# A change to a kernel

A Trainium2 kernel in Tile for eight cores. Each change is traced through the code before it is run; then its result is given, and at the end why.

## The inputs

From the reference program:

~~~python
kernel_name = 'mk_adaln_d1_jaxref_r8_09cd5b'
_drawn_inputs = setup_float32
def setup_float32(seed: int=0):
    np.random.seed(seed)
    _w = jnp.asarray
    def _L0_attn_setup():
        import jax, jax.numpy as jnp
        import numpy as np
        D = 128
        key = jax.random.key(0)
        ks = jax.random.split(key, 7)
        s = 1.0 / np.sqrt(D)
        return {'x': jax.random.normal(ks[0], (4, 256, D), dtype=jnp.float32), 'Wq': jax.random.uniform(ks[1], (D, D), jnp.float32, -s, s), 'bq': jax.random.uniform(ks[2], (D,), jnp.float32, -s, s), 'Wk': jax.random.uniform(ks[3], (D, D), jnp.float32, -s, s), 'bk': jax.random.uniform(ks[4], (D,), jnp.float32, -s, s), 'Wv': jax.random.uniform(ks[5], (D, D), jnp.float32, -s, s), 'bv': jax.random.uniform(ks[6], (D,), jnp.float32, -s, s)}
    _L0_attn_in = _L0_attn_setup()
    def _L0_ffn_setup():
        import jax, jax.numpy as jnp
        import numpy as np
        EMBED_DIM = 128
        HIDDEN_DIM = 512
        NUM_EXPERTS = 8
        TOP_K = 2
        key = jax.random.key(0)
        ks = jax.random.split(key, 4)
        std1 = float(np.sqrt(2.0 / EMBED_DIM))
        std2 = float(np.sqrt(2.0 / HIDDEN_DIM))
        x = jax.random.normal(ks[0], (1, 256, EMBED_DIM), dtype=jnp.float32)
        w_router = jax.random.normal(ks[1], (EMBED_DIM, NUM_EXPERTS), dtype=jnp.float32) * 0.02
        w1 = jax.random.normal(ks[2], (NUM_EXPERTS, EMBED_DIM, HIDDEN_DIM), dtype=jnp.float32) * std1
        b1 = jnp.zeros((NUM_EXPERTS, HIDDEN_DIM), dtype=jnp.float32)
        w2 = jax.random.normal(ks[3], (NUM_EXPERTS, HIDDEN_DIM, EMBED_DIM), dtype=jnp.float32) * std2
        b2 = jnp.zeros((NUM_EXPERTS, EMBED_DIM), dtype=jnp.float32)
        return {'x': x, 'w_router': w_router, 'w1': w1, 'b1': b1, 'w2': w2, 'b2': b2}
    _L0_ffn_in = _L0_ffn_setup()
    _L0_c = _w((lambda *s: np.random.randn(*s).astype(np.float32) * 0.05)(4, 128))
    _L0_wmod = _w((lambda *s: np.random.randn(*s).astype(np.float32) * 0.05)(128, 6 * 128) * 128 ** (-0.5))
    _d = {'L0_attn_x': _L0_attn_in['x'], 'L0_attn_Wq': _L0_attn_in['Wq'], 'L0_attn_bq': _L0_attn_in['bq'], 'L0_attn_Wk': _L0_attn_in['Wk'], 'L0_attn_bk': _L0_attn_in['bk'], 'L0_attn_Wv': _L0_attn_in['Wv'], 'L0_attn_bv': _L0_attn_in['bv'], 'L0_ffn_w_router': _L0_ffn_in['w_router'], 'L0_ffn_w1': _L0_ffn_in['w1'], 'L0_ffn_b1': _L0_ffn_in['b1'], 'L0_ffn_w2': _L0_ffn_in['w2'], 'L0_ffn_b2': _L0_ffn_in['b2'], 'L0_c': _L0_c, 'L0_wmod': _L0_wmod}
    _x0 = _d['L0_attn_x']
    _d['L0_attn_x'] = jax.random.normal(jax.random.fold_in(jax.random.key(0), 1), (4, 1024, 128), dtype=_x0.dtype)
    del _x0
    return _d
def setup_float32(seed=0):
    import zlib
    import numpy as np
    out = dict(_drawn_inputs(seed))
    spreads = {'L0_ffn_b1': (0.0, 0.8), 'L0_ffn_b2': (0.0, 0.8)}
    factors = {'L0_attn_bq': 3.924, 'L0_attn_bk': 8.0, 'L0_attn_bv': 3.66}
    for name, (base, spread) in spreads.items():
        noise = np.random.default_rng([zlib.crc32(name.encode()), seed]).standard_normal(out[name].shape)
        drawn = base * np.exp(spread * noise) if base else spread * noise
        out[name] = jnp.asarray(drawn.astype(out[name].dtype))
    for name, factor in factors.items():
        out[name] = (out[name] * factor).astype(out[name].dtype)
    return out
def setup_inputs():
    return {k: jnp.asarray(v).astype(jnp.bfloat16) for k, v in setup_float32(0).items()}
~~~

## The kernel

This version passes the check below.

~~~python
from contextlib import ExitStack
import concourse.bass as bass
from concourse import mybir
from concourse.libnrt import (
    PhysicalAddress,
    get_dma_mask_from_physical,
    logical_to_physical_core_id,
)
ACT = mybir.ActivationFunctionType
ALU = mybir.AluOpType
AX = mybir.AxisListType
BF16 = mybir.dt.bfloat16
F32 = mybir.dt.float32
U32 = mybir.dt.uint32
P = 128
D = 128
E = 8
H = 512
NC = 8
T = 4
ARMS = 256
PAIRS = ((0, 2), (2, 2))
Q = 64
A = 16
PIECES = 3
NT = 2 * T
NEAR = 4
def input_shard_spec():
    batch = ("core_a", "core_b")
    return {
        "L0_attn_x": (batch, None, None),
        "L0_c": (batch, None),
    }
def _send_plan(arm):
    rank = arm.logical % NC
    node = arm.node_id_4
    base = arm.logical - rank
    phys = [logical_to_physical_core_id(base + r, node, trn_type="TRN2") for r in range(NC)]
    masks = [get_dma_mask_from_physical(phys[r], phys[0]) for r in range(NC)]
    return rank, PhysicalAddress.from_phys(phys[0], node_id=node), masks
def kernel(tc, ins, outs):
    nc = tc.nc
    out = outs[0]
    x = ins["L0_attn_x"]
    ET = mybir.EngineType
    with ExitStack() as ctx:
        const = ctx.enter_context(tc.sbuf_pool(name="const", bufs=1))
        work = ctx.enter_context(tc.sbuf_pool(name="work", bufs=2))
        gpool = ctx.enter_context(tc.sbuf_pool(name="gpool", bufs=6))
        psT = ctx.enter_context(tc.psum_pool(name="psT", bufs=2))
        psM = ctx.enter_context(tc.psum_pool(name="psM", bufs=2))
        def big():
            return psS.tile([P, 1024], F32, name="big", tag="big")
        def stt(dtype=F32):
            return psT.tile([P, 512], dtype, name="stt", tag="stt")
        def mid(dtype=F32):
            return psM.tile([P, 512], dtype, name="mid", tag="mid")
        front = ExitStack()
        attn = ExitStack()
        ps1 = front.enter_context(tc.psum_pool(name="ps1", bufs=1))
        ps_t = [ps1.tile([P, 512], BF16, name=f"ps_t{g}", tag=f"t{g}") for g in range(3)]
        ps_x = mid()
        ps_g = ps1.tile([P, 512], F32, name="ps_g")
        whole = [const.tile([P, n, 2 * D], BF16, name=f"every{i}") for i, n in enumerate((NC, 4, 4))]
        for ev in whole:
            nc.vector.memset(ev[:].bitcast(U32), 0)
        every = [ev[:] for ev in whole]
        with tc.manual_schedule():
            junk = const.tile([P, 512], BF16, name="junk")
            nc.gpsimd.memset(junk[:], 0.5)
            ident = const.tile([P, P], BF16, name="ident")
            nc.gpsimd.memset(ident[:], 1.0)
            nc.gpsimd.affine_select(
                out=ident[:], in_=ident[:], compare_op=ALU.is_equal, fill=0.0, base=0,
                pattern=[[-1, P]], channel_multiplier=1,
            )
            epst = const.tile([P, 1], F32, name="epst")
            nc.gpsimd.memset(epst[:], 1e-5)
            one4 = const.tile([P, 4], F32, name="one4")
            nc.gpsimd.memset(one4[:, 0:4:2], 0.0)
            nc.gpsimd.memset(one4[:, 1:4:2], 1.0)
            unfold = const.tile([P, P], BF16, name="unfold")
            nc.gpsimd.tensor_copy(out=unfold[:], in_=ident[:])
            nc.gpsimd.memset(unfold[0:1, :], -1.0)
            nc.gpsimd.memset(unfold[:, 0:1], 0.0)
            ones0 = const.tile([P, P], BF16, name="ones0")
            nc.gpsimd.memset(ones0[:], 0.0)
            nc.gpsimd.memset(ones0[:, 0:1], 1.0)
            e0 = const.tile([1, P], BF16, name="e0")
            nc.gpsimd.memset(e0[:], 0.0)
            nc.gpsimd.memset(e0[:, 0:1], 1.0)
            xn = const.tile([P, NT, D], BF16, name="xn")
            nc.gpsimd.memset(xn[:, :, 0:1], 1.0)
            gqk = const.tile([P, D], BF16, name="gqk")
            nc.gpsimd.memset(gqk[:, 0:1], 0.0)
            eidx = const.tile([P, E], F32, name="eidx")
            nc.gpsimd.iota(eidx[:], pattern=[[1, E]], base=0, channel_multiplier=0,
                           allow_small_or_imprecise_dtypes=True)
            tmask = const.tile([P, T], F32, name="tmask")
            nc.gpsimd.memset(tmask[:], 1.0)
            for base, sign in ((0, 1), (E - 1, -1)):
                nc.gpsimd.affine_select(
                    out=tmask[:], in_=tmask[:], compare_op=ALU.is_ge, fill=0.0, base=base,
                    pattern=[[-E * sign, T]], channel_multiplier=sign,
                )
            mhalf = const.tile([P, 2], F32, name="mhalf")
            nc.gpsimd.memset(mhalf[:], -0.5)
            fix = const.tile([P, 2], F32, name="fix")
            nc.gpsimd.memset(fix[:, 0:1], 1.0)
            nc.gpsimd.memset(fix[:, 1:2], 0.0)
            nc.gpsimd.memset(fix[0:1, 0:1], 0.0)
            nc.gpsimd.memset(fix[0:1, 1:2], 1.0)
            vt = const.tile([P, NT, D + 1], BF16, name="vt")
            nc.gpsimd.memset(vt[:, :, D : D + 1], 1.0)
        cc = ctx.enter_context(
            tc.collective(replica_groups=[list(range(NC))], shared_outs=[ev[:] for ev in whole], sems=4)
        )
        recv = cc.sems
        with tc.manual_schedule():
            nc.scalar.preload_act_table_set("natural_log_exp_and_others")
            xs = const.tile([P, 2, T, D], BF16, name="xs")
            x_v = x.rearrange("b (h p j) d -> (b p) h j d", h=2, p=P, j=T)
            nc.sync.dma_start(out=xs[:, 0], in_=x_v[:, 0])
            nc.scalar.dma_start(out=xs[:, 1], in_=x_v[:, 1])
            ccol = const.tile([P, 1], BF16, name="ccol")
            nc.sync.dma_start(out=ccol[:], in_=ins["L0_c"].rearrange("b d -> d b"))
            wmod = const.tile([P, 6, D], BF16, name="wmod")
            nc.scalar.dma_start(out=wmod[:], in_=ins["L0_wmod"].rearrange("k (s d) -> k s d", s=6))
            wq = const.tile([P, D], BF16, name="wq")
            nc.sync.dma_start(out=wq[:], in_=ins["L0_attn_Wq"][:, :])
            wk = const.tile([P, D], BF16, name="wk")
            nc.scalar.dma_start(out=wk[:], in_=ins["L0_attn_Wk"][:, :])
            wv = const.tile([P, D], BF16, name="wv")
            nc.sync.dma_start(out=wv[:], in_=ins["L0_attn_Wv"][:, :])
            bq = const.tile([P, 1], BF16, name="bq")
            nc.sync.dma_start(out=bq[:], in_=ins["L0_attn_bq"].rearrange("(d o) -> d o", o=1))
            bv = const.tile([1, D], BF16, name="bv")
            nc.sync.dma_start(out=bv[:], in_=ins["L0_attn_bv"].rearrange("(o d) -> o d", o=1))
            half_pe = nc.tensor.partition_id() % 2
            w1 = const.tile([P, E, P, 4], BF16, name="w1")
            w2 = const.tile([P, E, 4, D], BF16, name="w2")
            wr = const.tile([P, E], BF16, name="wr")
            b1 = const.tile([P, E, 4], BF16, name="b1")
            b1r = const.tile([1, 2, H], BF16, name="b1r")
            for g in range(0, E, 2):
                nc.sync.dma_start(
                    out=w1[:, g : g + 2],
                    in_=ins["L0_ffn_w1"][g : g + 2].rearrange("e d (p c) -> d e p c", p=P),
                )
                nc.sync.dma_start(
                    out=w2[:, g : g + 2],
                    in_=ins["L0_ffn_w2"][g : g + 2].rearrange("e (p c) d -> p e c d", p=P),
                )
                if g == 0:
                    nc.sync.dma_start(out=b1r[:], in_=ins["L0_ffn_b1"].rearrange("(o e) h -> o e h", o=1)[:, 0:2])
                    nc.sync.dma_start(out=wr[:], in_=ins["L0_ffn_w_router"][:, :])
                    nc.sync.dma_start(out=b1[:], in_=ins["L0_ffn_b1"].rearrange("e (p c) -> p e c", p=P))
                    rank_sp = nc.sync.partition_id()
                    half = rank_sp % 2
                    xo = const.tile([P, T, D], BF16, name="xo")
                    x_own = x[:, bass.ds(half * (T * P), T * P), :]
                    nc.sync.dma_start(
                        out=xo[:, 0:2], in_=x_own.rearrange("b (p j) d -> (b p) j d", p=P)[:, 0:2]
                    )
                    for j in range(2):
                        for h in range(2):
                            nc.sync.dma_start(
                                out=xo[j * Q : (j + 1) * Q, 2 + h],
                                in_=x_own.rearrange("o (a h b j) d -> (o b) a h j d", a=A, b=4, h=2)[:, :, h, 2 + j],
                            )
            ce = const.tile([P, 1], F32, name="ce")
            nc.scalar.activation(out=ce[:], in_=ccol[:], func=ACT.Exp, scale=-1.0)
            xt = xs[:].rearrange("p h j d -> p (h j) d")
            st = const.tile([P, NT, 6], F32, name="st")
            mv1 = const.tile([P, NT, 2], F32, name="mv1")
            rstd = const.tile([P, NT], F32, name="rstd")
            lnv = const.tile([P, NT], F32, name="lnv")
            scol = const.tile([P, 1], BF16, name="scol")
            def bn(t):
                nc.vector.bn_stats(out=st[:, t], in_=xt[:, t])
            def aggr(t):
                nc.vector.bn_aggr(out=mv1[:, t], in_=st[:, t])
            def inv_std(g):
                s = slice(g * 4, g * 4 + 4)
                nc.scalar.activation(out=lnv[:, s], in_=mv1[:, s, 1], func=ACT.Ln, bias=epst[:])
                nc.scalar.activation(out=rstd[:, s], in_=lnv[:, s], func=ACT.Exp, scale=-0.5)
            nmr3 = const.tile([P, 1], F32, name="nmr3")
            def warm(k, n=512, dst=None):
                dst = ps_x if dst is None else dst
                for _ in range(k):
                    nc.tensor.matmul(dst[:, 0:n], lhsT=junk[:, 0:P], rhs=junk[:, 0:n], start=True, stop=True)
            warm(6)
            ps_w = mid()
            ps_v = stt()
            mqk = const.tile([P, D], BF16, name="mqk")
            uq = const.tile([P, 1], F32, name="uq")
            wvT = const.tile([P, D], BF16, name="wvT")
            ps_m = stt()
            bn(0)
            for t in range(1, 5):
                bn(t)
                aggr(t - 1)
            inv_std(0)
            nc.vector.tensor_scalar(out=ce[:], in0=ce[:], scalar1=1.0, scalar2=None, op0=ALU.add)
            bn(5)
            aggr(4)
            nc.vector.reciprocal(out=ce[:], in_=ce[:])
            bn(6)
            aggr(5)
            nc.vector.tensor_tensor(out=scol[:], in0=ccol[:], in1=ce[:], op=ALU.mult)
            bn(7)
            aggr(6)
            nc.vector.scalar_tensor_tensor(
                out=nmr3[:], in0=mv1[:, 3, 0:1], scalar=-1.0, in1=rstd[:, 3:4], op0=ALU.mult, op1=ALU.mult
            )
            aggr(7)
            nc.tensor.matmul(ps_w[:, 0:128], lhsT=wq[:], rhs=wk[:], start=True, stop=True)
            for i, s in enumerate((0, 1, 3, 4)):
                nc.tensor.matmul(ps_m[:, i : i + 1], lhsT=wmod[:, s], rhs=scol[:], start=True, stop=True)
            for i, s in enumerate((2, 5)):
                nc.tensor.matmul(ps_g[:, i * D : i * D + D], lhsT=scol[:].to_broadcast([P, P]), rhs=wmod[:, s],
                                 start=True, stop=True)
            nc.tensor.matmul(ps_v[:, 0:128], lhsT=wv[:], rhs=ident[:], start=True, stop=True)
            nc.scalar.copy(out=mqk[:], in_=ps_w[:, 0:128])
            inv_std(1)
            warm(1)
            nc.tensor.matmul(ps_w[:, 128:129], lhsT=wk[:], rhs=bq[:], start=True, stop=True)
            nc.scalar.copy(out=uq[:], in_=ps_w[:, 128:129])
            modc = const.tile([P, 4], F32, name="modc")
            gsg = const.tile([P, 2, D], F32, name="gsg")
            gab = const.tile([P, 2, D], F32, name="gab")
            gate = const.tile([P, 2, D], F32, name="gate")
            def gate_op(step, i=0):
                raw = ps_g[:, i * D : i * D + D]
                if step == 0:
                    nc.vector.tensor_scalar(
                        out=gsg[:, i], in0=raw, scalar1=0.0, scalar2=-0.5, op0=ALU.is_ge, op1=ALU.add
                    )
                elif step == 1:
                    nc.vector.scalar_tensor_tensor(
                        out=gab[:, i], in0=raw, scalar=4.0, in1=gsg[:, i], op0=ALU.mult, op1=ALU.mult
                    )
                else:
                    nc.vector.scalar_tensor_tensor(
                        out=gate[:, i], in0=gab[:, i], scalar=0.5, in1=gsg[:, i], op0=ALU.max, op1=ALU.mult
                    )
            uT = const.tile([P, NT, P], BF16, name="uT")
            groups = ((0, 4), (4, 2), (6, 2))
            def xn_tile(t):
                if t == 3:
                    nc.scalar.activation(
                        out=xn[:, t, 1:D], in_=xt[:, t, 1:D], func=ACT.Identity, scale=rstd[:, t : t + 1],
                        bias=nmr3[:],
                    )
                else:
                    eng = nc.gpsimd if t == 7 else nc.vector
                    eng.tensor_scalar(
                        out=xn[:, t, 1:D], in0=xt[:, t, 1:D], scalar1=mv1[:, t, 0:1],
                        scalar2=rstd[:, t : t + 1], op0=ALU.subtract, op1=ALU.mult,
                    )
                g = 0 if t < 4 else (t - 4) // 2 + 1
                i = t - groups[g][0]
                nc.tensor.transpose(ps_t[g][:, i * P : (i + 1) * P], xn[:, t], ident[:])
            def untranspose(g):
                t0, n = groups[g]
                dst = uT[:, t0 : t0 + n]
                src = ps_t[g][:, 0 : n * P].rearrange("p (j t) -> p j t", j=n)
                if g < 2:
                    nc.scalar.copy(out=dst, in_=src)
                else:
                    nc.vector.tensor_copy(out=dst, in_=src)
            lmod = const.tile([P, P], BF16, name="lmod")
            nqk = const.tile([P, D], BF16, name="nqk")
            for t in range(8):
                xn_tile(t)
                if t == 0:
                    nc.vector.tensor_tensor(out=modc[:], in0=ps_m[:, 0:4], in1=one4[:], op=ALU.add)
                if t == 1:
                    nc.vector.tensor_scalar(
                        out=lmod[:, 1:P], in0=unfold[:, 1:P], scalar1=modc[:, 1:2], scalar2=None, op0=ALU.mult
                    )
                    nc.vector.tensor_copy(out=lmod[:, 0:1], in_=modc[:, 0:1])
                    nc.tensor.matmul(ps_m[:, 128:256], lhsT=mqk[:], rhs=lmod[:], start=True, stop=True)
                if t == 3:
                    nc.scalar.activation(
                        out=nqk[:, 0:1], in_=ps_m[:, 128:129], func=ACT.Identity, bias=uq[:]
                    )
                    nc.scalar.copy(out=nqk[:, 1:D], in_=ps_m[:, 129:256])
                    untranspose(0)
                if t == 4:
                    nc.tensor.matmul(ps_m[:, 257:384], lhsT=nqk[:], rhs=lmod[:, 1:P], start=True, stop=True)
                if t == 5:
                    untranspose(1)
                    nc.scalar.copy(out=wvT[:], in_=ps_v[:, 0:128])
                warm(1, 128)
            lmod2 = const.tile([P, P], BF16, name="lmod2")
            nc.gpsimd.tensor_scalar(
                out=lmod2[:, 1:P], in0=unfold[:, 1:P], scalar1=modc[:, 3:4], scalar2=None, op0=ALU.mult
            )
            nc.gpsimd.tensor_copy(out=lmod2[:, 0:1], in_=modc[:, 2:3])
            wrm = const.tile([P, 2, E], F32, name="wrm")
            wrs = const.tile([P, 2, 2, E], BF16, name="wrs")
            wrp = const.tile([P, 2, E], BF16, name="wrp")
            b1z = const.tile([P, E - 2, H], BF16, name="b1z")
            for i in (0, 4, 5):
                nc.gpsimd.memset(b1z[:, i].bitcast(U32), 0)
            nc.sync.dma_start(out=b1z[0:1], in_=ins["L0_ffn_b1"].rearrange("(o e) h -> o e h", o=1)[:, 2:8])
            b2 = const.tile([P, D], BF16, name="b2")
            nc.gpsimd.memset(b2[:].bitcast(U32), 0)
            nc.sync.dma_start(
                out=b2[0 : T * E],
                in_=ins["L0_ffn_b2"].rearrange("(o e) d -> o e d", o=1).to_broadcast([T, E, D]),
            )
            wtb = const.tile([P, P], BF16, name="wtb")
            nc.gpsimd.memset(wtb[:].bitcast(U32), 0)
            gate_op(0)
            nc.vector.tensor_copy(out=gqk[:, 1:D], in_=ps_m[:, 257:384])
            untranspose(2)
            uTf = uT[:].rearrange("p t q -> p (t q)")
            ps_q0, ps_q1 = mid(), mid()
            nc.tensor.matmul(ps_q0[:, 0:P], lhsT=gqk[:], rhs=uTf[:, bass.ds(half_pe * (T * P), P)],
                             start=True, stop=True)
            nc.tensor.matmul(ps_q1[:, 0:P], lhsT=gqk[:], rhs=uTf[:, bass.ds(half_pe * (T * P) + P, P)],
                             start=True, stop=True)
            for h in range(2):
                nc.tensor.matmul(
                    ps_q1[:, (1 + h) * P : (2 + h) * P], lhsT=gqk[:],
                    rhs=uTf[:, bass.ds(half_pe * (T * P) + 2 * P, 2 * P)].rearrange(
                        "p (j a h b) -> p h j b a", j=2, a=A, b=4
                    )[:, h],
                    start=True, stop=True,
                )
            nc.tensor.matmul(ps_v[:, 128:256], lhsT=lmod[:], rhs=wvT[:], start=True, stop=False)
            nc.tensor.matmul(ps_v[:, 128:256], lhsT=e0[:], rhs=bv[:], start=False, stop=True)
            qT = const.tile([P, T * P], BF16, name="qT")
            nc.vector.tensor_copy(out=qT[:, 0:P], in_=ps_q0[:, 0:P])
            gate_op(1)
            gate_op(2)
            nc.scalar.copy(out=qT[:, P:512], in_=ps_q1[:, 0 : 3 * P])
            nc.scalar.copy(out=gate[:, 1], in_=ps_g[:, D : 2 * D])
            x1 = const.tile([P, T, D], F32, name="x1")
            h2T = const.tile([P, T, P], BF16, name="h2T")
            u2T = const.tile([P, T, P], BF16, name="u2T")
            w1p = const.tile([P, 5, P, 4], BF16, name="w1p")
            pss, pTs, pso = {}, {}, {}
            s2 = const.tile([P, T, 9], F32, name="s2")
            nc.gpsimd.memset(s2[:, :, 6:8], 0.0)
            mv = const.tile([P, T, 2], F32, name="mv")
            xd = const.tile([P, T, D], F32, name="xd")
            dn = const.tile([P, T], F32, name="dn")
            r2 = const.tile([P, T], F32, name="r2")
            rs = const.tile([P, T], F32, name="rs")
            nmx = const.tile([P, T], BF16, name="nmx")
            def scores(t):
                ps_s = pss[t] = big()
                for g in range(2):
                    nc.tensor.matmul(
                        ps_s[:, g * 512 : (g + 1) * 512], lhsT=qT[:, t * P : (t + 1) * P],
                        rhs=uTf[:, g * 512 : (g + 1) * 512], start=True, stop=True,
                    )
                nc.vector.tensor_reduce(
                    out=nmx[:, t : t + 1], in_=ps_s[:], axis=AX.X, op=ALU.max, negate=True
                )
            def max_row(t):
                row = mid() if t < 2 else pss[t]
                nc.tensor.matmul(row[:, 0:P], lhsT=nmx[:, t : t + 1].to_broadcast([P, P]), rhs=ident[:],
                                 start=True, stop=True)
                nc.scalar.copy(out=qT[0:1, t * P : (t + 1) * P], in_=row[0:1, 0:P])
            pst = {}
            def scores_t(t, gs=(0, 1)):
                if t >= 2 and 0 in gs:
                    wide = big()
                    for g in range(2):
                        pst[t, g] = wide[:, g * 512 : (g + 1) * 512]
                for g in gs:
                    if t < 2:
                        pst[t, g] = stt()[:]
                    for k in range(4):
                        nc.tensor.matmul(pst[t, g][:, k * P : (k + 1) * P], lhsT=uT[:, g * 4 + k],
                                         rhs=qT[:, t * P : (t + 1) * P], start=True, stop=True)
            def exps(t, g):
                if g == 0:
                    pTs[t] = work.tile([P, NT, P], BF16, name="pT", tag="pT")
                nc.scalar.activation(
                    out=pTs[t][:, g * 4 : g * 4 + 4].rearrange("p t q -> p (t q)"), in_=pst[t, g], func=ACT.Exp
                )
            def attend(t, kts=range(NT)):
                if kts[0] == 0:
                    pso[t] = mid()
                ps_o = pso[t]
                for kt in kts:
                    nc.tensor.matmul(
                        ps_o[:, 0 : D + 1], lhsT=pTs[t][:, kt], rhs=vt[:, kt], start=(kt == 0), stop=(kt == NT - 1)
                    )
            def ln2(t, steps):
                c = slice(t, t + 1)
                for step in steps:
                    if step == "x":
                        nc.vector.scalar_tensor_tensor(
                            out=xd[:, t], in0=xo[:, t], scalar=pso[t][:, D : D + 1], in1=pso[t][:, 0:D],
                            op0=ALU.mult, op1=ALU.add,
                        )
                    elif step == "d":
                        nc.vector.tensor_copy(out=dn[:, c], in_=pso[t][:, D : D + 1])
                    elif step == "e":
                        nc.vector.scalar_tensor_tensor(
                            out=s2[:, t, 8:9], in0=dn[:, c], scalar=1e-5 * D, in1=dn[:, c], op0=ALU.mult, op1=ALU.mult
                        )
                    elif step == "s":
                        nc.vector.bn_stats(out=s2[:, t, 0:6], in_=xd[:, t])
                    elif step == "a":
                        nc.vector.bn_aggr(out=mv[:, t], in_=s2[:, t])
                        nc.gpsimd.tensor_tensor(out=r2[:, c], in0=mv[:, t, 1:2], in1=mhalf[:, 0:1], op=ALU.pow)
                    else:
                        xn2 = work.tile([P, D], BF16, name="xn2", tag="xn2")
                        nc.vector.tensor_scalar(
                            out=xn2[:], in0=xd[:, t], scalar1=mv[:, t, 0:1], scalar2=r2[:, c],
                            op0=ALU.subtract, op1=ALU.mult,
                        )
                        bank = stt()
                        ps_h[t] = bank[:, 0 : P // 2].bitcast(BF16)
                        ps_l[0] = bank[:, P : P + T * E]
                        nc.tensor.transpose(ps_h[t], xn2[:], ident[:])
            ps_h, ps_l = {}, [None]
            def ln2_out(t):
                nc.vector.tensor_scalar(
                    out=u2T[:, t], in0=ps_h[t],
                    scalar1=fix[:, 0:1], scalar2=fix[:, 1:2], op0=ALU.mult, op1=ALU.add,
                )
            def ln2_mod(t):
                nc.vector.tensor_scalar(
                    out=h2T[:, t], in0=ps_h[t],
                    scalar1=modc[:, 3:4], scalar2=modc[:, 2:3], op0=ALU.mult, op1=ALU.add,
                )
            FOLDED = (0, 1, 2, 6, 7)
            ps_f = {}
            w1pf = w1p[:].rearrange("p e h c -> p e (h c)")
            def fold_up(e, bank):
                ps_f[e] = bank[:, 0:512]
                biased = e == 2
                nc.tensor.matmul(ps_f[e], lhsT=lmod2[:], rhs=w1[:, e].rearrange("p h c -> p (h c)"),
                                 start=True, stop=not biased)
                if biased:
                    nc.tensor.matmul(ps_f[e], lhsT=ident[:], rhs=b1z[:, 0], start=False, stop=True)
            def fold_out(e):
                if e < 3:
                    nc.scalar.copy(out=w1pf[:, e], in_=ps_f[e])
                else:
                    nc.vector.tensor_tensor(out=w1pf[:, e - 3], in0=ps_f[e], in1=b1z[:, e - 2], op=ALU.add)
            def bias_up(e):
                nc.gpsimd.tensor_tensor(out=w1pf[0:1, e], in0=w1pf[0:1, e], in1=b1r[:, e], op=ALU.add)
            front.close()
            psS = attn.enter_context(tc.psum_pool(name="psS", bufs=2, reuse_waits="tile"))
            gbb = const.tile([P, D], BF16, name="gbb")
            b2g = const.tile([P, T, D], BF16, name="b2g")
            w2g = const.tile([P, E, 4, D], BF16, name="w2g")
            def gate_w2(e, cs=range(4)):
                for c in cs:
                    nc.gpsimd.tensor_tensor(out=w2g[:, e, c], in0=w2[:, e, c], in1=gbb[:], op=ALU.mult)
            wvg = const.tile([P, D], BF16, name="wvg")
            nc.vector.tensor_tensor(out=wvg[:], in0=ps_v[:, 128:256], in1=gate[:, 0], op=ALU.mult)
            scores(0)
            fold_up(0, mid())
            fold_out(0)
            scores(1)
            ps_vv = [stt() for _ in range(2)]
            for t in range(NT):
                nc.tensor.matmul(ps_vv[t // 4][:, (t % 4) * P : (t % 4 + 1) * P], lhsT=uT[:, t], rhs=wvg[:],
                                 start=True, stop=True)
            for g in range(2):
                if g == 1:
                    max_row(0)
                nc.scalar.copy(
                    out=vt[:, g * 4 : g * 4 + 4, 0:D], in_=ps_vv[g][:].rearrange("p (t d) -> p t d", t=4)
                )
            for i in range(2):
                nc.gpsimd.tensor_scalar(
                    out=wrm[:, i], in0=wr[:], scalar1=modc[:, 3 - i : 4 - i], scalar2=None, op0=ALU.mult
                )
            nc.gpsimd.tensor_copy(out=wrs[:, 0], in_=wrm[:])
            nc.gpsimd.tensor_tensor(out=wrs[:, 1], in0=wrm[:], in1=wrs[:, 0], op=ALU.subtract)
            nc.gpsimd.tensor_scalar(
                out=gsg[:, 1], in0=gate[:, 1], scalar1=0.0, scalar2=-0.5, op0=ALU.is_ge, op1=ALU.add
            )
            nc.gpsimd.tensor_tensor(out=gab[:, 1], in0=gate[:, 1], in1=gsg[:, 1], op=ALU.mult)
            nc.gpsimd.tensor_scalar(
                out=gab[:, 1], in0=gab[:, 1], scalar1=4.0, scalar2=0.5, op0=ALU.mult, op1=ALU.max
            )
            nc.gpsimd.tensor_tensor(out=gbb[:], in0=gab[:, 1], in1=gsg[:, 1], op=ALU.mult)
            gate_w2(0)
            bias_up(0)
            scores(2)
            scores_t(0)
            exps(0, 0)
            max_row(1)
            scores(3)
            exps(0, 1)
            scores_t(1, (0,))
            max_row(2)
            exps(1, 0)
            attend(0, range(4))
            scores_t(1, (1,))
            exps(1, 1)
            attend(0, range(4, NT))
            ps_r = pso[0][:, 256 : 256 + E]
            for k in range(4):
                nc.tensor.matmul(ps_r, lhsT=(unfold, ones0)[k // 2][:], rhs=wrs[:, k % 2, k // 2],
                                 start=(k == 0), stop=(k == 3))
            scores_t(2, (0,))
            max_row(3)
            scores_t(2, (1,))
            exps(2, 0)
            exps(2, 1)
            attend(1)
            scores_t(3)
            exps(3, 0)
            exps(3, 1)
            fold_up(1, big())
            fold_out(1)
            nc.scalar.preload_act_table_set("gelu_apprx_tanh_and_others")
            order = (
                "x0 d0 s0 y0 e0 a0 w0 y1 x1 d1 s1 e1 a1 w1 b1 P2 n0 p3 q3 n1 x2 d2 F2 g0 g1 s2 e2 a2 x3 d3"
            ).split()
            for step in order:
                k, t = step[0], int(step[1])
                if k == "y":
                    if t == 0:
                        nc.vector.tensor_copy(out=wrp[:, 0], in_=ps_r)
                    else:
                        nc.vector.tensor_tensor(out=wrp[:, 1], in0=ps_r, in1=wrp[:, 0], op=ALU.subtract)
                    continue
                if k == "b":
                    bias_up(t)
                    continue
                if k == "w":
                    gate_w2(1 + t // 4, (t % 4,))
                    continue
                if k in "Ppq":
                    attend(t, {"P": range(NT), "p": range(4), "q": range(4, NT)}[k])
                elif k == "F":
                    fold_up(t, mid())
                    fold_out(t)
                elif k == "g":
                    ln2_out(t)
                else:
                    ln2(t, k)
            mine = [const.tile([P, 2, D], BF16, name=f"mine{i}") for i in range(2)]
            acc = const.tile([P, T, D], F32, name="acc")
            h2f = h2T[:].rearrange("p t q -> p (t q)")
            gts = {}
            u2f = u2T[:].rearrange("p t q -> p (t q)")
            def gt_of(u):
                if u not in gts:
                    gts[u] = gpool.tile([P, 4, T * P], BF16, name="gt", tag="gt")
                return gts[u]
            def up_part(u, part):
                e, t0, n = u
                gt = gt_of(u)
                w = n * P
                if e in FOLDED:
                    ps = psF.tile([P, 1024], F32, name="up", tag="up")
                    for c in range(4):
                        nc.tensor.matmul(ps[:, c * w : (c + 1) * w], lhsT=w1p[:, FOLDED.index(e), :, c],
                                         rhs=u2f[:, t0 * P : t0 * P + w], start=True, stop=True)
                    nc.scalar.activation(
                        out=gt[:, :, 0:w], in_=ps[:, 0 : 4 * w].rearrange("p (c q) -> p c q", c=4),
                        func=ACT.Gelu_apprx_tanh,
                    )
                    return
                ps = psF.tile([P, 1024], F32, name="up", tag="up")
                for i in range(2):
                    c = part * 2 + i
                    nc.tensor.matmul(ps[:, i * 512 : (i + 1) * 512], lhsT=w1[:, e, :, c],
                                     rhs=h2f[:], start=True, stop=True)
                for i in range(2):
                    c = part * 2 + i
                    nc.scalar.activation(
                        out=gt[:, c], in_=ps[:, i * 512 : (i + 1) * 512], func=ACT.Gelu_apprx_tanh,
                        bias=b1[:, e, c : c + 1],
                    )
            ps2 = {}
            def down(u, ts):
                e, t0, n = u
                if u not in ps2:
                    if e < 3 and t0 > 0:
                        ps2[u] = ps2[e, 0, n][2:]
                    else:
                        bank = mid() if e in (0, 3, 5, 6) else stt()
                        ps2[u] = [bank[:, t * P : (t + 1) * P] for t in range(T)]
                order = [(t, c) for t in ts for c in range(4)]
                for t, c in order:
                    nc.tensor.matmul(
                        ps2[u][t], lhsT=gts[u][:, c, t * P : (t + 1) * P],
                        rhs=w2g[:, e, c], start=(c == 0), stop=(c == 3),
                    )
            def combine(u):
                e, t0, n = u
                for t in range(n):
                    tt = t0 + t
                    nc.vector.scalar_tensor_tensor(
                        out=mine[tt // 2][:, tt % 2] if e == E - 1 else acc[:, tt], in0=ps2[u][t],
                        scalar=wt[:, tt, e : e + 1], in1=(x1 if e == 0 else acc)[:, tt],
                        op0=ALU.mult, op1=ALU.add,
                    )
            units = [(e, t0, n) for t0, n in PAIRS for e in (0, 1, 2)]
            units += [(e, 0, T) for e in (3, 4, 5)]
            tail = [(6, 0, 2), (7, 0, 2), (6, 2, 2)]
            units += tail
            attn.close()
            psF = ctx.enter_context(tc.psum_pool(name="psF", bufs=2, reuse_waits="tile"))
            slots = []
            for u in units:
                slots += [(u, 0)] if u[0] in FOLDED else [(u, 0), (u, 1)]
            up_part(*slots[0])
            up_part(*slots[1])
            fold_up(6, mid())
            ln2(3, "s")
            ln2(3, "e")
            ln2(3, "a")
            ln2(2, "n")
            ln2_mod(0)
            ln2_mod(1)
            up_part(*slots[2])
            ln2(3, "n")
            ln2_out(2)
            ln2_mod(2)
            ln2_out(3)
            down(units[0], (0, 1))
            for t in range(T):
                for i in range(2):
                    nc.tensor.matmul(ps_l[0][:, t * E : (t + 1) * E], lhsT=u2T[:, t], rhs=wrp[:, i],
                                     start=(i == 0), stop=(i == 1))
            nc.vector.reciprocal(out=rs[:], in_=dn[:])
            gate_w2(1, (2, 3))
            gate_w2(2)
            for t in range(T):
                nc.gpsimd.tensor_scalar(
                    out=x1[:, t], in0=xd[:, t], scalar1=rs[:, t : t + 1], scalar2=None, op0=ALU.mult
                )
            for e in range(3, 8):
                gate_w2(e)
                if e == 4:
                    nc.gpsimd.tensor_tensor(out=b2[:], in0=b2[:], in1=gbb[:], op=ALU.mult)
                    for t in range(T):
                        nc.gpsimd.tensor_scalar(
                            out=b2g[:, t], in0=b2[:], scalar1=tmask[:, t : t + 1], scalar2=None, op0=ALU.mult
                        )
            lg = const.tile([P, T, E], F32, name="lg")
            top = const.tile([P, T, E], F32, name="top")
            tix = const.tile([P, T, E], U32, name="tix")
            ld = const.tile([P, T, E], F32, name="ld")
            tif = const.tile([P, T, 2], F32, name="tif")
            mk = const.tile([P, 2, T, E], F32, name="mk")
            th = const.tile([P, T, E], F32, name="th")
            den = const.tile([P, T, E], F32, name="den")
            pe = const.tile([P, T, E], F32, name="pe")
            sm = const.tile([P, T], F32, name="sm")
            wt = const.tile([P, T, E], F32, name="wt")
            wT = const.tile([P, P], BF16, name="wT")
            def route_top():
                nc.vector.tensor_copy(out=lg[:], in_=ps_l[0].rearrange("p (t e) -> p t e", t=T))
                ln2_mod(3)
                for t in range(T):
                    nc.vector.max(out=top[:, t], in_=lg[:, t])
                nc.vector.tensor_tensor(
                    out=ld[:], in0=lg[:], in1=top[:, :, 0:1].to_broadcast([P, T, E]), op=ALU.subtract
                )
                for t in range(T):
                    nc.vector.max_index(out=tix[:, t], in_max=top[:, t], in_values=lg[:, t])
            def route_weights():
                nc.scalar.activation(out=th[:], in_=ld[:], func=ACT.Tanh, scale=0.5)
                fold_out(7)
                nc.vector.tensor_copy(out=tif[:], in_=tix[:, :, 0:2])
                nc.vector.tensor_scalar(out=den[:], in0=th[:], scalar1=-1.0, scalar2=1.0, op0=ALU.mult, op1=ALU.add)
                eb = eidx[:].rearrange("p (o e) -> p o e", o=1).to_broadcast([P, T, E])
                def mask(k):
                    nc.vector.tensor_tensor(
                        out=mk[:, k], in0=eb, in1=tif[:, :, k : k + 1].to_broadcast([P, T, E]), op=ALU.is_equal
                    )
                mask(0)
                nc.vector.reciprocal(out=den[:], in_=den[:])
                mask(1)
                nc.vector.scalar_tensor_tensor(
                    out=pe[:], in0=th[:], scalar=1.0, in1=den[:], op0=ALU.add, op1=ALU.mult
                )
                nc.vector.tensor_tensor(out=mk[:, 0], in0=mk[:, 0], in1=mk[:, 1], op=ALU.add)
                nc.vector.tensor_reduce(out=sm[:], in_=pe[:], axis=AX.X, op=ALU.add)
                nc.vector.tensor_tensor(out=pe[:], in0=pe[:], in1=mk[:, 0], op=ALU.mult)
                nc.vector.reciprocal(out=sm[:], in_=sm[:])
                nc.vector.tensor_tensor(
                    out=wt[:], in0=pe[:], in1=sm[:].rearrange("p (t o) -> p t o", o=1).to_broadcast([P, T, E]),
                    op=ALU.mult,
                )
                nc.vector.tensor_copy(out=wtb[:, 0 : T * E], in_=wt[:].rearrange("p t e -> p (t e)"))
                fold_out(6)
            def finish_unit(u):
                e = u[0]
                if e < 3:
                    if u == units[5]:
                        for e in range(3):
                            combine((e,) + PAIRS[0])
                            combine((e,) + PAIRS[1])
                    return
                if e == 3:
                    nc.vector.tensor_copy(out=wT[:], in_=ps_wt[:, 0:P])
                if e == 4:
                    nc.vector.tensor_tensor(
                        out=acc[:], in0=ps_b[0][:].rearrange("p (t d) -> p t d", t=T), in1=acc[:], op=ALU.add
                    )
                combine(u)
            ps_b = []
            def bias_down():
                ps_b.append(stt())
                for t in range(T):
                    nc.tensor.matmul(ps_b[0][:, t * P : (t + 1) * P], lhsT=wT[:], rhs=b2g[:, t],
                                     start=True, stop=True)
            late = None
            for k, (u, part) in enumerate(slots[:12]):
                if k == 1:
                    route_weights()
                if k == 8:
                    ps_wt = mid(BF16)
                    nc.tensor.transpose(ps_wt[:, 0:P], wtb[:], ident[:])
                if k == 0:
                    route_top()
                for j in ((3,), (4,), (5,), (6,), (7,), (8,), ())[k] if k < 7 else (k + 2,):
                    up_part(*slots[j])
                if late:
                    down(late, (2, 3))
                    finish_unit(late)
                    late = None
                if u[0] in FOLDED:
                    if k == 0:
                        fold_up(7, stt())
                    else:
                        down(u, (0, 1)[: u[2]])
                    finish_unit(u)
                elif part == 1:
                    if u[0] == 4:
                        bias_down()
                    down(u, (0, 1))
                    ps2[u[0], 0, 2] = ps2[u]
                    late = u
            u6, u7, u6b = tail
            combine((5, 0, 2))
            up_part(u6b, 0)
            down(u6, (0, 1))
            combine(u6)
            down(u7, (0, 1))
            combine(u7)
            last = [(7, 2, 1), (7, 3, 1)]
            ps_w7 = psF.tile([P, 1024], F32, name="up", tag="up")
            for i, u in enumerate(last):
                gt = gt_of(u)
                for c in range(4):
                    nc.tensor.matmul(ps_w7[:, i * 512 + c * P : i * 512 + (c + 1) * P], lhsT=w1p[:, FOLDED.index(7), :, c],
                                     rhs=u2f[:, u[1] * P : (u[1] + 1) * P], start=True, stop=True)
            for i, u in enumerate(last):
                nc.scalar.activation(
                    out=gts[u][:, :, 0:P], in_=ps_w7[:, i * 512 : (i + 1) * 512].rearrange("p (c q) -> p c q", c=4),
                    func=ACT.Gelu_apprx_tanh,
                )
            for e in (5, 6, 7):
                for t in (2, 3):
                    u = (e, t, 1)
                    src = {5: late, 6: u6b, 7: u}[e]
                    gt = gts[src][:, :, (t - src[1]) * P : (t - src[1] + 1) * P]
                    if (e, t) == (7, 3):
                        bank = psF.tile([P, 1024], F32, name="up", tag="up")
                    else:
                        bank = mid() if (e, t) in ((5, 3), (6, 2)) else stt()
                    ps2[u] = [bank[:, 0:P]]
                    for c in range(4):
                        nc.tensor.matmul(ps2[u][0], lhsT=gt[:, c], rhs=w2g[:, e, c], start=(c == 0), stop=(c == 3))
                    combine(u)
        out_v = out.rearrange("b (h p j) d -> p (b h) (j d)", h=2, p=P)
        left, right = slice(0, 2 * D), slice(2 * D, 4 * D)
        def send(i, rank, pa, mask, sem):
            def to(ap):
                return bass.Dst(ap, rid=pa.rid, pnc=pa.pnc, write_sem=sem.sem)
            if i == 0:
                moves = [(mine[0][:].rearrange("p t d -> p (t d)"), every[0][:, rank])]
            else:
                moves = [
                    (mine[1][j * Q + b * A : j * Q + (b + 1) * A, i - 1],
                     every[i][rank * A : (rank + 1) * A, b, j * D : (j + 1) * D])
                    for j in range(2) for b in range(4)
                ]
            cc.remote_dma_fused([
                bass.RemoteDMATransfer(
                    dma_engine_mask=mask, pieces=[([bass.Src(src)], [to(dst)]) for src, dst in moves],
                )
            ])
        parts = ((0, 1, NEAR, recv[0]), (0, NEAR, NC, recv[3]), (1, 0, NC, recv[1]), (2, 0, NC, recv[2]))
        def await_part(masks, i, lo, hi, sem):
            total = sum(bin(m).count("1") for m in masks[lo:hi])
            cc.wait_inc(sem, total, acquire=[every[i][:, lo:hi] if i == 0 else every[i]])
        for arm in tc.SwitchCoreId([mybir.EngineType.Pool], n=ARMS):
            rank, pa, masks = _send_plan(arm)
            if rank == 0:
                cc.wait_entry_barrier(synchronizes=[ev[:] for ev in whole])
                for part in parts[:2]:
                    await_part(masks, *part)
            else:
                for i in range(PIECES):
                    send(i, rank, pa, masks[rank], recv[3] if i == 0 and rank >= NEAR else recv[i])
        with tc.If(rank_sp == 0):
            nc.sync.dma_start(out=out_v[:, 0, left], in_=mine[0][:].rearrange("p t d -> p (t d)"))
            for _, lo, hi, _ in parts[:2]:
                nc.sync.dma_start(out=out_v[:, lo:hi, left], in_=every[0][:, lo:hi])
        for arm in tc.SwitchCoreId([mybir.EngineType.Pool], n=ARMS):
            rank, pa, masks = _send_plan(arm)
            if rank == 0:
                for i in (1, 2):
                    send(i, 0, pa, masks[0], recv[i])
                for part in parts[2:]:
                    await_part(masks, *part)
        with tc.If(rank_sp == 0):
            for i in (1, 2):
                nc.sync.dma_start(
                    out=out.rearrange("b (r h c j) d -> (b r) h c (j d)", c=4, h=2, j=4)[:, i - 1, :, right],
                    in_=every[i],
                )
~~~

## The check

Each version is built for the chip and then run in the instruction-level simulator with its race detector on. The run must end, and the outputs must be finite and agree with the reference within bounds. A version can fail by a data race, a semaphore race, a deadlock, NaN or inf, wrong values, a read of memory that it has not written, or a refusal by the build. The simulator fills memory that was never written with NaN and refuses most reads of bytes that still belong to an earlier tile. Tile gives a tile its slot at its first write; tiles of one tag take their slots in the order in which the code first writes them, while other ready work may be reordered; a deadlock over slots is found when the kernel is built. The race detector takes semaphore waits and drains, with what follows from them, as order. Queue order serves between TensorE's matmuls and transposes, except in the row-tile case below; on another engine it does not order a compute instruction's write after an earlier compute instruction's read, whatever the distance. It also counts as data races, when nothing orders them, two engines on one PSUM bank and 32-partition quadrant, reads included; two matmuls from different row tiles of one tiling mode into one bank and quadrant; and two Pool instructions in which different Q7 cores both read or both write the same 16 partitions, the cores being counted from each operand's start partition. A wait on an engine's compute instruction covers its earlier compute instructions. Most reads of SBUF or PSUM bytes last written under another tensor's name are refused, padding included.

## Change 1, to the kernel above

~~~diff
--- before.py
+++ after.py
@@ -22,6 +22,7 @@
 PAIRS = ((0, 2), (2, 2))
 Q = 64
 A = 16
+B = 32
 PIECES = 3
 NT = 2 * T
 NEAR = 4
@@ -96,13 +97,6 @@
             eidx = const.tile([P, E], F32, name="eidx")
             nc.gpsimd.iota(eidx[:], pattern=[[1, E]], base=0, channel_multiplier=0,
                            allow_small_or_imprecise_dtypes=True)
-            tmask = const.tile([P, T], F32, name="tmask")
-            nc.gpsimd.memset(tmask[:], 1.0)
-            for base, sign in ((0, 1), (E - 1, -1)):
-                nc.gpsimd.affine_select(
-                    out=tmask[:], in_=tmask[:], compare_op=ALU.is_ge, fill=0.0, base=base,
-                    pattern=[[-E * sign, T]], channel_multiplier=sign,
-                )
             mhalf = const.tile([P, 2], F32, name="mhalf")
             nc.gpsimd.memset(mhalf[:], -0.5)
             fix = const.tile([P, 2], F32, name="fix")
@@ -302,13 +296,13 @@
             wrs = const.tile([P, 2, 2, E], BF16, name="wrs")
             wrp = const.tile([P, 2, E], BF16, name="wrp")
             b1z = const.tile([P, E - 2, H], BF16, name="b1z")
-            for i in (0, 4, 5):
+            for i in (4, 5):
                 nc.gpsimd.memset(b1z[:, i].bitcast(U32), 0)
             nc.sync.dma_start(out=b1z[0:1], in_=ins["L0_ffn_b1"].rearrange("(o e) h -> o e h", o=1)[:, 2:8])
             b2 = const.tile([P, D], BF16, name="b2")
             nc.gpsimd.memset(b2[:].bitcast(U32), 0)
             nc.sync.dma_start(
-                out=b2[0 : T * E],
+                out=b2[:].rearrange("(t e) d -> t e d", t=T)[:, 0:E],
                 in_=ins["L0_ffn_b2"].rearrange("(o e) d -> o e d", o=1).to_broadcast([T, E, D]),
             )
             wtb = const.tile([P, P], BF16, name="wtb")
@@ -437,11 +431,11 @@
             w1pf = w1p[:].rearrange("p e h c -> p e (h c)")
             def fold_up(e, bank):
                 ps_f[e] = bank[:, 0:512]
-                biased = e == 2
+                biased = e in (1, 2)
                 nc.tensor.matmul(ps_f[e], lhsT=lmod2[:], rhs=w1[:, e].rearrange("p h c -> p (h c)"),
                                  start=True, stop=not biased)
                 if biased:
-                    nc.tensor.matmul(ps_f[e], lhsT=ident[:], rhs=b1z[:, 0], start=False, stop=True)
+                    nc.tensor.matmul(ps_f[e], lhsT=e0[:], rhs=b1r[:, 1] if e == 1 else b1z[0:1, 0], start=False, stop=True)
             def fold_out(e):
                 if e < 3:
                     nc.scalar.copy(out=w1pf[:, e], in_=ps_f[e])
@@ -452,7 +446,6 @@
             front.close()
             psS = attn.enter_context(tc.psum_pool(name="psS", bufs=2, reuse_waits="tile"))
             gbb = const.tile([P, D], BF16, name="gbb")
-            b2g = const.tile([P, T, D], BF16, name="b2g")
             w2g = const.tile([P, E, 4, D], BF16, name="w2g")
             def gate_w2(e, cs=range(4)):
                 for c in cs:
@@ -519,7 +512,7 @@
             fold_out(1)
             nc.scalar.preload_act_table_set("gelu_apprx_tanh_and_others")
             order = (
-                "x0 d0 s0 y0 e0 a0 w0 y1 x1 d1 s1 e1 a1 w1 b1 P2 n0 p3 q3 n1 x2 d2 F2 g0 g1 s2 e2 a2 x3 d3"
+                "x0 d0 s0 y0 e0 a0 w0 y1 x1 d1 s1 e1 a1 w1 w2 w3 w4 P2 n0 p3 q3 n1 x2 d2 F2 g0 g1 s2 e2 a2 x3 d3"
             ).split()
             for step in order:
                 k, t = step[0], int(step[1])
@@ -631,8 +624,7 @@
                     nc.tensor.matmul(ps_l[0][:, t * E : (t + 1) * E], lhsT=u2T[:, t], rhs=wrp[:, i],
                                      start=(i == 0), stop=(i == 1))
             nc.vector.reciprocal(out=rs[:], in_=dn[:])
-            gate_w2(1, (2, 3))
-            gate_w2(2)
+            gate_w2(2, (1, 2, 3))
             for t in range(T):
                 nc.gpsimd.tensor_scalar(
                     out=x1[:, t], in0=xd[:, t], scalar1=rs[:, t : t + 1], scalar2=None, op0=ALU.mult
@@ -641,10 +633,6 @@
                 gate_w2(e)
                 if e == 4:
                     nc.gpsimd.tensor_tensor(out=b2[:], in0=b2[:], in1=gbb[:], op=ALU.mult)
-                    for t in range(T):
-                        nc.gpsimd.tensor_scalar(
-                            out=b2g[:, t], in0=b2[:], scalar1=tmask[:, t : t + 1], scalar2=None, op0=ALU.mult
-                        )
             lg = const.tile([P, T, E], F32, name="lg")
             top = const.tile([P, T, E], F32, name="top")
             tix = const.tile([P, T, E], U32, name="tix")
@@ -691,7 +679,7 @@
                     out=wt[:], in0=pe[:], in1=sm[:].rearrange("p (t o) -> p t o", o=1).to_broadcast([P, T, E]),
                     op=ALU.mult,
                 )
-                nc.vector.tensor_copy(out=wtb[:, 0 : T * E], in_=wt[:].rearrange("p t e -> p (t e)"))
+                nc.vector.tensor_copy(out=wtb[:].rearrange("p (t e) -> p t e", t=T)[:, :, 0:E], in_=wt[:])
                 fold_out(6)
             def finish_unit(u):
                 e = u[0]
@@ -712,7 +700,8 @@
             def bias_down():
                 ps_b.append(stt())
                 for t in range(T):
-                    nc.tensor.matmul(ps_b[0][:, t * P : (t + 1) * P], lhsT=wT[:], rhs=b2g[:, t],
+                    nc.tensor.matmul(ps_b[0][:, t * P : (t + 1) * P], lhsT=wT[t * B : t * B + E, :],
+                                     rhs=b2[t * B : t * B + E, :],
                                      start=True, stop=True)
             late = None
             for k, (u, part) in enumerate(slots[:12]):
~~~

### Trace

1. Hunks in order.
 - `B = 32` adds a Python constant.
 - The `tmask` tile, its memset and its two `affine_select` calls go (Pool, SBUF).
 - The b1z memset loop becomes `(4, 5)`.
 - The b2 load's destination becomes `b2[:].rearrange("(t e) d -> t e d", t=T)[:, 0:E]`.
 - `fold_up` treats e = 1 and e = 2 as biased, with `lhsT=e0[:]` and a one-row rhs.
 - The `b2g` tile goes.
 - `order` loses `b1` and gains `w2 w3 w4`.
 - The later gate calls become `gate_w2(2, (1, 2, 3))`.
 - The four `b2g` products go.
 - The `wtb` copy writes columns 32t..32t+7.
 - `bias_down` slices `wT` and `b2` at partitions 32t..32t+7. It writes one `stt` bank.

2. Are the removed names still read? `tmask` was read only by the deleted `b2g` products, and `b2g` only by the old `bias_down` rhs. Both readers are gone. No explicit wait goes with them, since every semaphore on these paths is generated.

3. Does b1z now expose unwritten bytes? The memset covers i = 4 and 5 on all partitions, and the DMA into `b1z[0:1]` fills all six planes on partition 0 only. Plane 0 on partitions 1..127 is never written. The readers are `rhs=... b1z[0:1, 0]`, which is partition 0 alone, and `b1z[:, e - 2]` in `fold_out` for e = 6, 7, which are planes 4 and 5. No reader touches the unwritten part of planes 0 to 3.

4. Is the new bias matmul right? `e0` is [1, 128] with a 1 in column 0, so e0.T @ row puts the 512 bias values into PSUM row 0 and adds zero elsewhere. For e = 1 the row is `b1r[:, 1]`, shape [1, 512], loaded from experts 0..1. For e = 2 it is plane 0 of b1z, which is expert 2. Both operands start at partition 0. The first matmul has `start=True, stop=False` and covers the whole [128, 512] bank, so the second adds onto set bits. The K = 128 matmul and the K = 1 one differ in tiling mode, so the check's clause about row tiles "of one tiling mode" does not name the pair, and both begin at row 0.

5. Is expert 1's bias added once? `bias_up(1)` came only from step `b1`, which is deleted. `bias_up(0)` stays and expert 0 is not biased in `fold_up`. Each is added once.

6. Is w2g complete? `gate_w2(1 + t // 4, (t % 4,))`: w0, w1, w2, w3 give e = 1 with c = 0, 1, 2, 3; w4 gives e = 2, c = 0. The later call gives e = 2, c = 1, 2, 3. Expert 0 is done earlier, and 3..7 by the loop. Every plane is written once, and before the `down` that reads it in program order.

7. Does wtb line up with wT? `wtb` is memset over all 128 columns, then the copy writes wt[:, t, e] to column 32t + e. The view is [128, 4, 8] on both sides. The transpose puts column 32t + e on partition 32t + e of `ps_wt`, and `finish_unit` at e = 3 copies all 128 columns into `wT`. So `wT[t * B : t * B + E, :]` holds the eight weights of tile t: partitions 0..7, 32..39, 64..71, 96..103.

8. Does b2 hold b2 rows at those partitions? The memset writes all 128 partitions, so nothing there is uninitialised. The destination of the DMA is [4, 8, 128]: dim 0 steps 32 partitions, dim 1 steps one partition, dim 2 is the row. The Trainium skill's page on DMA warns that an SBUF-side pattern whose non-leading dim steps whole partitions builds and runs but mis-addresses: the partition comes from dim 0 only, and the later step runs along the same partition's row. By that rule e = 0 lands on partitions 0, 32, 64, 96, and e = 1..7 land past b2's 256 bytes in whatever follows. On the chip that is a fault. Whether the simulator follows the flat indexing or the chip, and whether the builder objects, is not in the printed lines. This is therefore a genuine fault with an uncertain report: wrong values, an overwritten neighbour, or nothing in the simulator.

9. Pool then does `b2 = b2 * gbb` over all 128 partitions; b2 is fully initialised and gbb is written earlier. Nothing more arises there.

10. Are the `bias_down` operands legal? K = 8, M = 128, N = 128. lhsT and rhs start at the same partition, 0, 32, 64 or 96. The Trainium skill's TensorE page allows row positions at those four starts. The matmul shapes give no reason for a refusal.

11. Are the four matmuls ordered against each other? `ps_b.append(stt())` takes one tile, [128, 512] fp32 = 2 KiB per partition = one bank. The loop by hand:
 - t = 0: rows 0..7, row tile 0, output columns 0..127.
 - t = 1: rows 32..39, row tile 32, columns 128..255.
 - t = 2: row tile 64, columns 256..383.
 - t = 3: row tile 96, columns 384..511.
 Every output spans 128 partitions, so all four quadrants of one bank are written by all four row tiles. All four have the same K and M, so one tiling mode.

12. Could something order the pairs? Disjoint columns do not help: the Trainium skill's PSUM page states that different row tiles cannot write one bank at the same time, that such pairs raise the collision error, and that software must synchronise them. The four are consecutive TensorE instructions with no other instruction between them in the loop, and no wait on another engine's result separates t from t + 1, since wT and b2 are ready for all four together. Generated ordering between these TensorE instructions, which write one tile, is queue order, and the check says queue order does not serve across row tiles. The old code used K = 128 over all of `wT`, one row tile, so the case did not arise. The pair t = 0, t = 1 is an unordered conflicting pair on every schedule.

13. Do the neighbours of `bias_down` add anything? The previous matmuls, from `up_part` and `down(late, (2, 3))`, have K = 128 and other banks. The following `down(u, (0, 1))` is K = 128 into another tile. The vector read of `ps_b[0]` in `finish_unit` waits for the writers.

14. Weighing. The row-tile conflict in `bias_down` is met on every schedule that reaches it. The b2 destination comes earlier on the queue, but the skill says such a pattern builds and runs, so its harm would most likely appear as values, or stay hidden if the simulator indexes flatly, while the race detector reports the four matmuls. A refusal of that destination by the builder, or an access past the tensor, remains the main alternative. The forecast is a data race: four row tiles writing one PSUM bank.

Verdict before the run: it fails with a data race (chance of passing: 7 in 100).

### Result

The version read memory that it had not written, or went out of bounds.

~~~text
concourse.bass_interp.WorkerFailure: Worker process crashed during simulation: 1 (exit code 1), 2 (exit code 1), 3 (exit code 1), 4 (exit code 1), 5 (exit code 1), 6 (exit code 1), 7 (exit code 1), 8 (exit code 1)
Worker 1 raised ValueError: b2_317: access pattern [[4096, 4], [1, 1024]] at element offset 0, with 2-byte elements, spans bytes [0, 2048) of each partition, counted from the tensor's first byte there, but the tensor's bytes there are [0, 256). On trn2 a run past the end does not wrap into the next partition: it lands on whatever is allocated after the tensor in the same one. Keep the access inside the tensor, or allocate one tensor that covers the whole range
(The other workers' errors are in this exception's `raised`, and on stderr.)
~~~

## Trying a fix

Step 8 found it: `b2_317` is `b2`, and [1, 1024] is 8 rows of 128 elements run inside one partition, 2048 bytes against 256. One DMA per `t * B` block cures that. Steps 11 and 12 hold too, so `bias_down` needs K = 128 with zeroed `wT` planes.

~~~diff
--- before.py
+++ after.py
@@ -302,10 +302,10 @@
             b2 = const.tile([P, D], BF16, name="b2")
             nc.gpsimd.memset(b2[:].bitcast(U32), 0)
-            nc.sync.dma_start(
-                out=b2[:].rearrange("(t e) d -> t e d", t=T)[:, 0:E],
-                in_=ins["L0_ffn_b2"].rearrange("(o e) d -> o e d", o=1).to_broadcast([T, E, D]),
-            )
+            for t in range(T):
+                nc.sync.dma_start(out=b2[t * B : t * B + E, :], in_=ins["L0_ffn_b2"][:, :])
             wtb = const.tile([P, P], BF16, name="wtb")
             nc.gpsimd.memset(wtb[:].bitcast(U32), 0)
+            wT = const.tile([P, T, P], BF16, name="wT")
+            nc.gpsimd.memset(wT[:].bitcast(U32), 0)
             gate_op(0)
             nc.vector.tensor_copy(out=gqk[:, 1:D], in_=ps_m[:, 257:384])
@@ -645,5 +645,4 @@
             sm = const.tile([P, T], F32, name="sm")
             wt = const.tile([P, T, E], F32, name="wt")
-            wT = const.tile([P, P], BF16, name="wT")
             def route_top():
                 nc.vector.tensor_copy(out=lg[:], in_=ps_l[0].rearrange("p (t e) -> p t e", t=T))
@@ -691,5 +690,8 @@
                     return
                 if e == 3:
-                    nc.vector.tensor_copy(out=wT[:], in_=ps_wt[:, 0:P])
+                    for t in range(T):
+                        nc.vector.tensor_copy(
+                            out=wT[t * B : t * B + E, t], in_=ps_wt[t * B : t * B + E, 0:P]
+                        )
                 if e == 4:
                     nc.vector.tensor_tensor(
@@ -701,6 +703,5 @@
                 ps_b.append(stt())
                 for t in range(T):
-                    nc.tensor.matmul(ps_b[0][:, t * P : (t + 1) * P], lhsT=wT[t * B : t * B + E, :],
-                                     rhs=b2[t * B : t * B + E, :],
+                    nc.tensor.matmul(ps_b[0][:, t * P : (t + 1) * P], lhsT=wT[:, t], rhs=b2[:],
                                      start=True, stop=True)
             late = None
~~~

Each b2 DMA now steps partitions in dim 0 only. Plane t of `wT` is zero outside partitions 32t to 32t + 7, so a K = 128 product picks tile t's weights without a mask, and all four matmuls share one row tile. `wT` grows by 768 bytes per partition, less than `b2g` freed. The new risks are the small copies at partitions 32, 64 and 96 and some fault elsewhere in the change; both look slight. Chance of passing: 88 in 100.

The patched version passed the check.

The run confirms that the split load and the rebuilt `bias_down` pass together; the row-tile half was never run alone, and the patched version was not run on a chip. The patch cures the fault and adds no order for its own sake. It gives up the 8-row operands at 32t, and pays with a larger `wT`, one more Pool memset, and four copies and four b2 DMAs, each in place of one. K = 128 is one cure, not a need as the try says: a PSUM bank for each row tile would also keep to the clause. `tmask` and `b2g` stay removed.

## Why change 1 failed

The Trainium skill's DMA page gives the deciding rule: an SBUF-side pattern takes its partition from dim 0 only, and later steps run along that partition's row. The starting kernel's `out=b2[0 : T * E]` kept the partition dim whole, 32 partitions with one row each. A chip would be harmed: the page reports from measurement on trn2 that such a pattern builds, runs and puts data in unrelated SBUF bytes.

The second fault's rule is the check's clause on row tiles of one mode in one bank and quadrant, with the skill's PSUM page behind it. The K = 128 product over all of `wT` had kept the starting kernel clear of it.

The trace in hindsight. Step 8 derived the overrun correctly: "e = 1..7 land past b2's 256 bytes". It then left the outcome open, and step 14 ranked the matmuls first on the thought that the harm might "stay hidden if the simulator indexes flatly". Nothing printed supports that. An access past the tensor follows from the rule that step 8 had just stated, and step 14 itself named it as part of the main alternative. The load also precedes `bias_down` in the data flow, through `b2`; the two are on different engines' queues, so step 14's "comes earlier on the queue" is false as worded.

The row-tile fault of steps 11 and 12 rests on the check's clause. No run reported it, since the simulation of the failing version ended first and the patched version no longer has it: its four matmuls all use K = 128 from partition 0.

To carry over. When a later dim of a DMA's SBUF side steps whole partitions, and it is not a destination walked through a DGE shape register, take partitions from dim 0 alone, work out the bytes that the start offset and the later dims span, and compare them with the tensor's bytes per partition; an excess is an out-of-bounds access.
